# Pacing the record gathers on the GpSimd queue in the second layer's blend-and-count pass

A Trainium2 kernel in raw Bass, reviewed for correctness before it was run.

## The reference

~~~python
import numpy as np
import jax
import jax.numpy as jnp
def _softmax(x, axis=-1):
    return jax.nn.softmax(x, axis=axis)
def _gelu(x):
    return jax.nn.gelu(x, approximate=True)
def _silu(x):
    return jax.nn.silu(x)
def _sigmoid(x):
    return jax.nn.sigmoid(x)
def _layernorm(x, axis=-1, eps=1e-05):
    m = jnp.mean(x, axis=axis, keepdims=True)
    v = jnp.var(x, axis=axis, keepdims=True)
    return (x - m) / jnp.sqrt(v + eps)
def _scatter_add(tgt, idx, src, axis=0):
    return tgt.at[idx].add(src)
def _segment_sum(src, seg, n):
    return jax.ops.segment_sum(src, seg, n)
kernel_name = 'mk_gnn_preln_d4_gnn_r32_7301e0'
def setup_inputs(seed: int=0):
    np.random.seed(seed)
    _w = jnp.asarray
    def _rec_inputs():
        import jax
        import jax.numpy as jnp
        _gk = jax.random.key(seed)
        x = -0.0003713 + 1 * jax.random.normal(jax.random.fold_in(_gk, 1), (3125, 128), jnp.float32)
        src = jax.random.randint(jax.random.fold_in(_gk, 2), (50000,), 0, 3125, jnp.int32)
        dst = jnp.minimum((3125 * jax.random.uniform(jax.random.fold_in(_gk, 3), (50000,)) ** 2.0).astype(jnp.int32), 99999)
        _o = jnp.argsort(dst, stable=True)
        src = src[_o]
        dst = dst[_o]
        edge_weight = jax.random.uniform(jax.random.fold_in(_gk, 13), (50000,), jnp.float32, 0.0, 0.999999)
        return (x, src, dst, edge_weight)
    x, src, dst, edge_weight = _rec_inputs()
    def _L0_gnn_setup():
        import jax, jax.numpy as jnp
        import numpy as np
        N = 3125
        D = 128
        E = 50000
        H = 4
        ALPHA = 0.2
        key = jax.random.key(seed)
        k1, k2, k3 = jax.random.split(key, 3)
        inputs = jax.random.normal(k1, (N, D), dtype=jnp.float32)
        edge_index = jax.random.randint(k2, (2, E), 0, N, dtype=jnp.int32)
        W = jnp.ones((H, D), dtype=jnp.float32)
        stdv = 1.0 / np.sqrt(2.0 * D)
        a = jax.random.uniform(k3, (H, 2 * D), minval=-stdv, maxval=stdv, dtype=jnp.float32)
        return {'inputs': inputs, 'edge_index': edge_index, 'W': W, 'a': a}
    _L0_gnn_all = _L0_gnn_setup()
    _L0_gnn_in = {k: v for k, v in _L0_gnn_all.items() if k in ('W', 'a')}
    del _L0_gnn_all
    def _L1_gnn_setup():
        import jax, jax.numpy as jnp
        import numpy as np
        C = 1.0
        N_NODES = 3125
        N_EDGES = 18750
        D = 128
        EPS = 1e-15
        DEN_EPS = 1e-10
        def _artanh(x):
            return jnp.arctanh(jnp.clip(x, -1.0 + 1e-07, 1.0 - 1e-07))
        def _safe_norm(v):
            return jnp.clip(jnp.linalg.norm(v, axis=-1, keepdims=True), EPS)
        def expmap0(u, c):
            sc = jnp.sqrt(c)
            un = _safe_norm(u)
            return jnp.tanh(sc * un) * u / (sc * un)
        def logmap0(p, c):
            sc = jnp.sqrt(c)
            pn = _safe_norm(p)
            return _artanh(sc * pn) * p / (sc * pn)
        def mobius_scalar_mul(r, v, c):
            sc = jnp.sqrt(c)
            vn = _safe_norm(v)
            return jnp.tanh(r * _artanh(sc * vn)) * v / (sc * vn)
        def weighted_midpoint_spmm(x_hyp, c, rows, cols, vals):
            gamma = 2.0 / jnp.clip(1.0 - c * jnp.sum(x_hyp * x_hyp, axis=-1, keepdims=True), EPS)
            gx = gamma * x_hyp
            num = jax.ops.segment_sum(vals[:, None] * gx[cols], rows, num_segments=N_NODES)
            den = jax.ops.segment_sum(vals * (gamma[:, 0] - 1.0)[cols], rows, num_segments=N_NODES)[:, None]
            sign = jnp.where(den >= 0, 1.0, -1.0)
            den = sign * jnp.clip(jnp.abs(den), DEN_EPS)
            two_mean = num / den
            return mobius_scalar_mul(0.5, two_mean, c)
        key = jax.random.key(seed)
        k1, k2, k3, k4 = jax.random.split(key, 4)
        x = jax.random.normal(k1, (N_NODES, D), dtype=jnp.float32) * 0.05
        rows = jnp.sort(jax.random.randint(k2, (N_EDGES,), 0, N_NODES, dtype=jnp.int32))
        cols = jax.random.randint(k3, (N_EDGES,), 0, N_NODES, dtype=jnp.int32)
        vals = jax.random.uniform(k4, (N_EDGES,), dtype=jnp.float32)
        return {'x': x, 'rows': rows, 'cols': cols, 'vals': vals}
    _L1_gnn_all = _L1_gnn_setup()
    _L1_gnn_in = {k: v for k, v in _L1_gnn_all.items() if k in ()}
    del _L1_gnn_all
    def _L2_gnn_setup():
        import jax, jax.numpy as jnp
        import numpy as np
        ALPHA = 0.2
        EPS = 1e-16
        def gat_layer(x, W, a, src, dst, n_nodes, concat):
            h = x @ W
            f = h.shape[-1]
            s_src = h @ a[:f]
            s_dst = h @ a[f:]
            score = s_src[src] + s_dst[dst]
            edge_e = jnp.exp(-jax.nn.leaky_relu(score, ALPHA))
            rowsum = jax.ops.segment_sum(edge_e, src, num_segments=n_nodes)
            msg = jax.ops.segment_sum(edge_e[:, None] * h[dst], src, num_segments=n_nodes)
            h_prime = msg / (rowsum[:, None] + EPS)
            return jax.nn.elu(h_prime) if concat else h_prime
        key = jax.random.key(seed)
        ks = jax.random.split(key, 6)
        N, E = (3125, 100000)
        nfeat, nhid, nout, nheads = (128, 64, 128, 8)
        x = jax.random.normal(ks[0], (N, nfeat), jnp.float32)
        edge_index = jax.random.randint(ks[1], (2, E), 0, N)
        W1 = jax.random.normal(ks[2], (nheads, nfeat, nhid), jnp.float32) * (1.0 / np.sqrt(nfeat))
        a1 = jax.random.normal(ks[3], (nheads, 2 * nhid), jnp.float32) * 0.1
        W2 = jax.random.normal(ks[4], (nheads * nhid, nout), jnp.float32) * (1.0 / np.sqrt(nheads * nhid))
        a2 = jax.random.normal(ks[5], (2 * nout,), jnp.float32) * 0.1
        return {'x': x, 'edge_index': edge_index, 'W1': W1, 'a1': a1, 'W2': W2, 'a2': a2}
    _L2_gnn_all = _L2_gnn_setup()
    _L2_gnn_in = {k: v for k, v in _L2_gnn_all.items() if k in ('W1', 'a1', 'W2', 'a2')}
    del _L2_gnn_all
    def _L3_gnn_setup():
        import jax, jax.numpy as jnp
        import numpy as np
        N_NODES = 3125
        N_HYPEREDGES = 30000
        N_INC = 9375
        IN_CH = 128
        HID = 256
        OUT_CH = 128
        EPS = 1e-05
        def _hconv(x, node_idx, he_idx, W, b):
            x = x @ W
            ones = jnp.ones((node_idx.shape[0],), x.dtype)
            d = jax.ops.segment_sum(ones, node_idx, num_segments=N_NODES)
            bd = jax.ops.segment_sum(ones, he_idx, num_segments=N_HYPEREDGES)
            Dinv = jnp.where(d > 0, 1.0 / jnp.maximum(d, 1.0), 0.0)
            Binv = jnp.where(bd > 0, 1.0 / jnp.maximum(bd, 1.0), 0.0)
            he = jax.ops.segment_sum(x[node_idx], he_idx, num_segments=N_HYPEREDGES) * Binv[:, None]
            out = jax.ops.segment_sum(he[he_idx], node_idx, num_segments=N_NODES) * Dinv[:, None]
            return out + b
        def _bn(x, g, be):
            m = x.mean(axis=0)
            v = x.var(axis=0)
            return (x - m) * jax.lax.rsqrt(v + EPS) * g + be
        key = jax.random.key(seed)
        ks = jax.random.split(key, 14)
        x = jax.random.normal(ks[0], (N_NODES, IN_CH), jnp.float32)
        node_idx = jax.random.randint(ks[1], (N_INC,), 0, N_NODES)
        he_idx = jax.random.randint(ks[2], (N_INC,), 0, N_HYPEREDGES)
        edge = jnp.stack([node_idx, he_idx], axis=0)
        s1 = 1.0 / np.sqrt(IN_CH)
        s2 = 1.0 / np.sqrt(HID)
        return {'x': x, 'edge': edge, 'W1': jax.random.normal(ks[3], (IN_CH, HID), jnp.float32) * s1, 'b1': jnp.zeros((HID,), jnp.float32), 'g1': jnp.ones((HID,), jnp.float32), 'be1': jnp.zeros((HID,), jnp.float32), 'W2': jax.random.normal(ks[4], (HID, HID), jnp.float32) * s2, 'b2': jnp.zeros((HID,), jnp.float32), 'g2': jnp.ones((HID,), jnp.float32), 'be2': jnp.zeros((HID,), jnp.float32), 'W3': jax.random.normal(ks[5], (HID, OUT_CH), jnp.float32) * s2, 'b3': jnp.zeros((OUT_CH,), jnp.float32)}
    _L3_gnn_all = _L3_gnn_setup()
    _L3_gnn_in = {k: v for k, v in _L3_gnn_all.items() if k in ('W1', 'b1', 'g1', 'be1', 'W2', 'b2', 'g2', 'be2', 'W3', 'b3')}
    del _L3_gnn_all
    return {'x': x, 'src': src, 'dst': dst, 'edge_weight': edge_weight, 'L0_gnn_W': _L0_gnn_in['W'], 'L0_gnn_a': _L0_gnn_in['a'], 'L2_gnn_W1': _L2_gnn_in['W1'], 'L2_gnn_a1': _L2_gnn_in['a1'], 'L2_gnn_W2': _L2_gnn_in['W2'], 'L2_gnn_a2': _L2_gnn_in['a2'], 'L3_gnn_W1': _L3_gnn_in['W1'], 'L3_gnn_b1': _L3_gnn_in['b1'], 'L3_gnn_g1': _L3_gnn_in['g1'], 'L3_gnn_be1': _L3_gnn_in['be1'], 'L3_gnn_W2': _L3_gnn_in['W2'], 'L3_gnn_b2': _L3_gnn_in['b2'], 'L3_gnn_g2': _L3_gnn_in['g2'], 'L3_gnn_be2': _L3_gnn_in['be2'], 'L3_gnn_W3': _L3_gnn_in['W3'], 'L3_gnn_b3': _L3_gnn_in['b3']}
def reference(x, src, dst, edge_weight, L0_gnn_W, L0_gnn_a, L2_gnn_W1, L2_gnn_a1, L2_gnn_W2, L2_gnn_a2, L3_gnn_W1, L3_gnn_b1, L3_gnn_g1, L3_gnn_be1, L3_gnn_W2, L3_gnn_b2, L3_gnn_g2, L3_gnn_be2, L3_gnn_W3, L3_gnn_b3):
    import jax
    import jax.numpy as jnp
    def _L0_gnn_ref(inputs, edge_index, W, a):
        import jax, jax.numpy as jnp
        import numpy as np
        N = 3125
        D = 128
        E = 50000
        H = 4
        ALPHA = 0.2
        src, dst = (edge_index[0], edge_index[1])
        outs = []
        for hd in range(H):
            h = inputs * W[hd]
            s_src = h @ a[hd, :D]
            s_dst = h @ a[hd, D:]
            logits = s_src[src] + s_dst[dst]
            e = jnp.exp(jax.nn.leaky_relu(logits, ALPHA))
            rowsum = jax.ops.segment_sum(e, src, num_segments=N)
            agg = jax.ops.segment_sum(e[:, None] * h[dst], src, num_segments=N)
            h_prime = agg / rowsum[:, None]
            outs.append(jax.nn.elu(h_prime))
        return jnp.mean(jnp.stack(outs, axis=-1), axis=-1)
    def _L1_gnn_ref(x, rows, cols, vals):
        import jax, jax.numpy as jnp
        import numpy as np
        C = 1.0
        N_NODES = 3125
        N_EDGES = 18750
        D = 128
        EPS = 1e-15
        DEN_EPS = 1e-10
        def _artanh(x):
            return jnp.arctanh(jnp.clip(x, -1.0 + 1e-07, 1.0 - 1e-07))
        def _safe_norm(v):
            return jnp.clip(jnp.linalg.norm(v, axis=-1, keepdims=True), EPS)
        def expmap0(u, c):
            sc = jnp.sqrt(c)
            un = _safe_norm(u)
            return jnp.tanh(sc * un) * u / (sc * un)
        def logmap0(p, c):
            sc = jnp.sqrt(c)
            pn = _safe_norm(p)
            return _artanh(sc * pn) * p / (sc * pn)
        def mobius_scalar_mul(r, v, c):
            sc = jnp.sqrt(c)
            vn = _safe_norm(v)
            return jnp.tanh(r * _artanh(sc * vn)) * v / (sc * vn)
        def weighted_midpoint_spmm(x_hyp, c, rows, cols, vals):
            gamma = 2.0 / jnp.clip(1.0 - c * jnp.sum(x_hyp * x_hyp, axis=-1, keepdims=True), EPS)
            gx = gamma * x_hyp
            num = jax.ops.segment_sum(vals[:, None] * gx[cols], rows, num_segments=N_NODES)
            den = jax.ops.segment_sum(vals * (gamma[:, 0] - 1.0)[cols], rows, num_segments=N_NODES)[:, None]
            sign = jnp.where(den >= 0, 1.0, -1.0)
            den = sign * jnp.clip(jnp.abs(den), DEN_EPS)
            two_mean = num / den
            return mobius_scalar_mul(0.5, two_mean, c)
        x_hyp = expmap0(x, C)
        x_hyp_agg = weighted_midpoint_spmm(x_hyp, C, rows, cols, vals)
        x_euc_agg = logmap0(x_hyp_agg, C)
        return x_euc_agg
    def _L2_gnn_ref(x, edge_index, W1, a1, W2, a2):
        import jax, jax.numpy as jnp
        import numpy as np
        ALPHA = 0.2
        EPS = 1e-16
        def gat_layer(x, W, a, src, dst, n_nodes, concat):
            h = x @ W
            f = h.shape[-1]
            s_src = h @ a[:f]
            s_dst = h @ a[f:]
            score = s_src[src] + s_dst[dst]
            edge_e = jnp.exp(-jax.nn.leaky_relu(score, ALPHA))
            rowsum = jax.ops.segment_sum(edge_e, src, num_segments=n_nodes)
            msg = jax.ops.segment_sum(edge_e[:, None] * h[dst], src, num_segments=n_nodes)
            h_prime = msg / (rowsum[:, None] + EPS)
            return jax.nn.elu(h_prime) if concat else h_prime
        N = x.shape[0]
        src, dst = (edge_index[0], edge_index[1])
        deg = jax.ops.segment_sum(jnp.ones(src.shape[0], jnp.float32), src, num_segments=N)
        heads = [gat_layer(x, W1[i], a1[i], src, dst, N, True) for i in range(W1.shape[0])]
        x_ = jnp.concatenate(heads, axis=1)
        h = gat_layer(x_, W2, a2, src, dst, N, False)
        h = jnp.where((deg == 0.0)[:, None], x, h)
        return jax.nn.elu(h)
    def _L3_gnn_ref(x, edge, W1, b1, g1, be1, W2, b2, g2, be2, W3, b3):
        import jax, jax.numpy as jnp
        import numpy as np
        N_NODES = 3125
        N_HYPEREDGES = 30000
        N_INC = 9375
        IN_CH = 128
        HID = 256
        OUT_CH = 128
        EPS = 1e-05
        def _hconv(x, node_idx, he_idx, W, b):
            x = x @ W
            ones = jnp.ones((node_idx.shape[0],), x.dtype)
            d = jax.ops.segment_sum(ones, node_idx, num_segments=N_NODES)
            bd = jax.ops.segment_sum(ones, he_idx, num_segments=N_HYPEREDGES)
            Dinv = jnp.where(d > 0, 1.0 / jnp.maximum(d, 1.0), 0.0)
            Binv = jnp.where(bd > 0, 1.0 / jnp.maximum(bd, 1.0), 0.0)
            he = jax.ops.segment_sum(x[node_idx], he_idx, num_segments=N_HYPEREDGES) * Binv[:, None]
            out = jax.ops.segment_sum(he[he_idx], node_idx, num_segments=N_NODES) * Dinv[:, None]
            return out + b
        def _bn(x, g, be):
            m = x.mean(axis=0)
            v = x.var(axis=0)
            return (x - m) * jax.lax.rsqrt(v + EPS) * g + be
        node_idx = edge[0]
        he_idx = edge[1]
        h = _bn(jax.nn.relu(_hconv(x, node_idx, he_idx, W1, b1)), g1, be1)
        h = _bn(jax.nn.relu(_hconv(h, node_idx, he_idx, W2, b2)), g2, be2)
        h = jax.nn.relu(_hconv(h, node_idx, he_idx, W3, b3))
        return h
    edge_index = jnp.stack([src, dst])
    h = jnp.maximum(_layernorm(x, axis=-1), 0.0)
    x = x + _L0_gnn_ref(h, edge_index, L0_gnn_W, L0_gnn_a)
    h = jnp.maximum(_layernorm(x, axis=-1), 0.0)
    x = x + _L1_gnn_ref(h, src, dst, edge_weight)
    h = jnp.maximum(_layernorm(x, axis=-1), 0.0)
    x = x + _L2_gnn_ref(h, edge_index, L2_gnn_W1, L2_gnn_a1, L2_gnn_W2, L2_gnn_a2)
    h = jnp.maximum(_layernorm(x, axis=-1), 0.0)
    x = x + _L3_gnn_ref(h, edge_index, L3_gnn_W1, L3_gnn_b1, L3_gnn_g1, L3_gnn_be1, L3_gnn_W2, L3_gnn_b2, L3_gnn_g2, L3_gnn_be2, L3_gnn_W3, L3_gnn_b3)
    return x
_drawn_inputs = setup_inputs
def setup_inputs(seed=0):
    import zlib
    import numpy as np
    out = dict(_drawn_inputs(seed))
    spreads = {'L0_gnn_W': (1.0, 0.2),
     'L3_gnn_b1': (0.0, 0.1),
     'L3_gnn_g1': (1.0, 0.6),
     'L3_gnn_be1': (0.0, 0.267),
     'L3_gnn_b2': (0.0, 0.289),
     'L3_gnn_g2': (1.0, 0.6),
     'L3_gnn_be2': (0.0, 0.1),
     'L3_gnn_b3': (0.0, 0.1)}
    factors = {'edge_weight': 26.537, 'L2_gnn_a1': 2.945, 'L2_gnn_a2': 30.507}
    for name, (base, spread) in spreads.items():
        noise = np.random.default_rng([zlib.crc32(name.encode()), seed]).standard_normal(out[name].shape)
        drawn = base * np.exp(spread * noise) if base else spread * noise
        out[name] = jnp.asarray(drawn.astype(out[name].dtype))
    for name, factor in factors.items():
        out[name] = (out[name] * factor).astype(out[name].dtype)
    return out
~~~

## The kernel before

This version passed the check below.

Parts that the change does not touch are left out, as marked.

~~~python
from contextlib import ExitStack
import concourse.bass as bass
from concourse import mybir
F32 = mybir.dt.float32
F16 = mybir.dt.float16
BF16 = mybir.dt.bfloat16
I32 = mybir.dt.int32
ALU = mybir.AluOpType
ACT = mybir.ActivationFunctionType
AX = mybir.AxisListType
P = 128
N = 3125
D = 128
E = 50000
NB = -(-N // P)
NP = NB * P
ET = -(-E // P)
ETP = 512
BJ = 32
IH = P // BJ
IL = NP // IH
BLOCKS = NP // BJ
GROUP = 10
NO_NODE = 4000.0
class Ctx:
# ... lines 26 to 31 left out
    def sb(self, name, shape, dt=F32):
        return self.stack.enter_context(self.nc.sbuf_tensor(f"{self.stage}_{name}", shape, dt))
    def ps(self, name, shape=(P, 512), dt=F32):
        return self.stack.enter_context(self.nc.psum_tensor(f"{self.stage}_{name}", list(shape), dt))
# ... lines 36 to 41 left out
    def sem(self, name):
        self.sems.append(self.nc.alloc_semaphore(f"{self.stage}_{name}"))
# ... lines 44 to 241 left out
HIGH_BITS = -4096
TANH_ONE = 7.99881172180175781
# ... lines 244 to 262 left out
class Division:
    GROUP = 5
    GROUPS = NB // GROUP
# ... lines 266 to 389 left out
def scores_once(nc, K, h, w_all, w_col, a_col, s_col, d_col, s_rows, y, passed, table, listed, rec_dram):
    heads = w_col.shape[1]
    LANES, RING, STRIPS = 8, 4, 7
    with ExitStack() as stack:
# ... lines 394 to 396 left out
        HALF = NP // 2
# ... lines 398 to 564 left out
IN_FLIGHT = 4
PUT_EARLY, PUT_BEFORE = 48, 102
SLOT_ROWS = 416
SLOTS = SLOT_ROWS * P
MOST_PASSES = -(-(E + ET) // SLOT_ROWS)
LOAD_ROWS = SLOT_ROWS // 4
GROUP_E = 8
GROUPS_E = 49
ROUND_MAGIC = 12582912.0
TOP_DEGREE = 4000.0
RECORD = 4 * (D + 1) + 4
RECORD_GROUP = 5
KEY_STEP = 4096.0
# ... lines 578 to 635 left out
def count_before(nc, K):
    RING = 3
    BANKS = 4
    SPAN = (GROUP_E + 1) * NB
# ... lines 640 to 698 left out
def order_nodes(nc, K, row_dram):
    ON_DVE = 12
# ... lines 701 to 852 left out
    for t in range(first, end):
        lanes = min(P, E - t * P)
        if t % IN_FLIGHT == 0 and t:
            wait_landed(pool, listed, t)
        pool.indirect_dma_start(table, bass.IndirectOffsetOnAxis(ap=K["place"][0:lanes, t:t + 1], axis=0),
                                K["record"][0:lanes, t, :], None).then_inc(listed[t % IN_FLIGHT], 16)
def blank_table(nc, K, table):
    n_passes = nc.values_load(K["passes"][0:1, 0:1], min_val=1, max_val=MOST_PASSES)
    with nc.Fori(0, n_passes) as turn:
        with ExitStack() as stack:
            blanked = Ctx(nc, stack, "blank").sem("blanked")
            with nc.Block() as block:
                @block.sync
                def _(sp):
                    blank = K["zero"].bitcast(I32)[0:LOAD_ROWS, 0:2 * P]
                    sp.dma_start(slot_rows(table, turn), blank.unsqueeze(1).to_broadcast([LOAD_ROWS, 4, 2 * P])).then_inc(blanked, 16)
                    sp.wait_ge(blanked, 16)
        end_pass(nc)
def place_edges(nc, K, x_dram, table, listed):
    EQUAL, FOUND = 3, 3
    with ExitStack() as stack:
        c = Ctx(nc, stack, "place")
        earlier = c.sb("earlier", [P, 4, P], F16)
        ident16 = c.sb("ident16", [P, P], F16)
        same = c.sb("same", [P, EQUAL, 4, P], F16)
        picked = c.sb("picked", [P, 2, GROUP_E, 2, NB])
        place = c.sb("place", [P, 2, GROUP_E, 2])
        p_equal = [c.ps(f"p_equal{k}") for k in range(EQUAL)]
        p_found = [c.ps(f"p_found{k}") for k in range(FOUND)]
        begun, v, equal, masked, found, taken = (c.sem(n) for n in ("begun", "v", "equal", "masked", "found", "taken"))
        placed, zeroed, gathered = c.sem("placed"), c.sem("zeroed"), c.lanes("gathered")
        x = K["x"]
        block = stack.enter_context(nc.Block())
        tiles = GROUPS_E * GROUP_E
        def low_of(t):
            return K["low_wide"][:, t * P:(t + 1) * P]
        @block.gpsimd
        def _(pool):
            pool.memset(earlier[:, :, :], 0.0).then_inc(begun, 1)
            pool.wait_ge(begun, 1)
            pool.affine_select(out=earlier[:, :, :], in_=earlier[:, :, :], compare_op=ALU.is_ge, fill=-1.0,
                               base=-1, pattern=[[0, 4], [1, P]], channel_multiplier=-1).then_inc(begun, 1)
            pool.memset(x[:, NB - 1, :], 0.0).then_inc(zeroed, 1)
            pool.wait_ge(zeroed, 1)
            for b in range(NB):
                if b % IN_FLIGHT == 0 and b:
                    wait_landed(pool, gathered, b)
                pool.indirect_dma_start(x[:, b, :], None, x_dram, bass.IndirectOffsetOnAxis(ap=K["order"][:, b:b + 1], axis=0),
                                        bounds_check=N - 1, oob_is_err=False).then_inc(gathered[b % IN_FLIGHT], 16)
            for g in range(PUT_EARLY // GROUP_E):
                pool.wait_ge(placed, g + 1)
                put_records(pool, K, table, g * GROUP_E, (g + 1) * GROUP_E, listed)
            wait_landed(pool, gathered, NB)
        @block.vector
        def _(dve):
            step = Chain(dve, v)
            step(dve.tensor_copy(ident16[:, :], K["ident"][:, :]))
            for g in range(GROUPS_E):
                dve.wait_ge(found, g + 1)
                hot = K["block"][:, g * GROUP_E:(g + 1) * GROUP_E, :].unsqueeze(2).to_broadcast([P, GROUP_E, 2, NB])
                view = p_found[g % FOUND][:, 0:GROUP_E * 2 * NB].rearrange("p (t a b) -> p t a b", a=2, b=NB)
                step(dve.tensor_tensor(picked[:, g % 2, :, :, :], view, hot, ALU.mult))
                dve.sem_inc(taken, 1)
                step(dve.tensor_reduce(place[:, g % 2, :, :], picked[:, g % 2, :, :, :], AX.X, ALU.add))
                step(dve.scalar_tensor_tensor(K["place"][:, g * GROUP_E:(g + 1) * GROUP_E], place[:, g % 2, :, 0], float(P),
                                              place[:, g % 2, :, 1], ALU.mult, ALU.add))
                dve.sem_inc(placed, 1)
        @block.tensor
        def _(pe):
            def compare(q):
                if q >= EQUAL:
                    pe.wait_ge(masked, q - EQUAL + 1)
                bank = p_equal[q % EQUAL]
                pe.matmul(bank[:, :], ident16[:, :], earlier[:, :, :].rearrange("p a b -> p (a b)"), start=True, stop=True)
                for i in range(4):
                    last = add_product(pe, bank[:, i * P:(i + 1) * P], low_of(4 * q + i), low_of(4 * q + i))
                last.then_inc(equal, 1)
            def look_up(q):
                g, half = q // 2, q % 2
                bank = p_found[g % FOUND]
                if half == 0:
                    if g >= FOUND:
                        pe.wait_ge(taken, g - FOUND + 1)
                    clear(pe, K, bank, GROUP_E * 2 * NB)
                for i in range(4):
                    t, at = 4 * q + i, (half * 4 + i) * 2 * NB
                    add_product(pe, bank[:, at:at + 2 * NB], low_of(t), K["home"][:, g, :, :].rearrange("p a b -> p (a b)"))
                    add_product(pe, bank[:, at:at + NB], low_of(t), K["before"][:, g, half * 4 + i, :])
                pe.wait_ge(masked, q + 1)
                for i in range(4):
                    t, at = 4 * q + i, (half * 4 + i) * 2 * NB
                    last = add_product(pe, bank[:, at:at + NB], same[:, q % EQUAL, i, :], K["block"][:, t, :])
                if half == 1:
                    last.then_inc(found, 1)
            pe.wait_ge(begun, 2)
            pe.wait_ge(v, 1)
            compare(0)
            for q in range(tiles // 4):
                if q + 1 < tiles // 4:
                    compare(q + 1)
                look_up(q)
        @block.scalar
        def _(act):
            for q in range(tiles // 4):
                act.wait_ge(equal, q + 1)
                if q >= EQUAL:
                    act.wait_ge(found, (q - EQUAL) // 2 + 1)
                act.activation(same[:, q % EQUAL, :, :].rearrange("p a b -> p (a b)"), p_equal[q % EQUAL][:, :], ACT.Relu).then_inc(masked, 1)
PARTS = ((0, 9), (9, 8), (17, 8))
def broadcast(ap, count=P):
    return ap.unsqueeze(0).to_broadcast([count] + list(ap.shape))
def load_nodes(nc, K, x_dram):
    with ExitStack() as stack:
        c = Ctx(nc, stack, "load")
        zeroed, padded, loaded = c.sem("zeroed"), c.sem("padded"), c.sem("loaded")
        x = K["x"]
        tail = N - (NB - 1) * P
        block = stack.enter_context(nc.Block())
        @block.gpsimd
        def _(pool):
            pool.memset(K["zero"][:, :], 0.0)
            pool.memset(K["ident"][:, :], 0.0).then_inc(padded, 1)
            pool.memset(x[:, NB - 1, :], 0.0).then_inc(zeroed, 1)
            pool.memset(K["pad"][:, :], 0.0).then_inc(padded, 1)
            pool.wait_ge(padded, 2)
            pool.affine_select(out=K["ident"][:, :], in_=K["ident"][:, :], compare_op=ALU.not_equal, fill=1.0,
                               base=0, pattern=[[-1, P]], channel_multiplier=1)
            pool.affine_select(out=K["pad"][:, :], in_=K["pad"][:, :], compare_op=ALU.is_ge, fill=1.0,
                               base=N - 1, pattern=[[-P, NB]], channel_multiplier=-1)
        @block.sync
        def _(sp):
            sp.dma_start(x[:, 0:NB - 1, :], x_dram[0:(NB - 1) * P, :].rearrange("(b p) f -> p b f", p=P)).then_inc(loaded, 16)
            sp.wait_ge(zeroed, 1)
            sp.dma_start(x[0:tail, NB - 1, :], x_dram[(NB - 1) * P:N, :]).then_inc(loaded, 16)
            sp.wait_ge(loaded, 32)
def ball_points(nc, K, feat, h, gam):
    with ExitStack() as stack:
        c = Ctx(nc, stack, "ball")
        big = [c.sb(f"big{k}", [P, NB, D])[:, :, :] for k in range(6)]
        acc = c.sb("acc", [P, NB, 16])
        norm, th, s2 = c.sb("norm", [P, NB]), c.sb("th", [P, NB]), c.sb("s2", [P, NB])
        cols = [c.sb(f"col{k}", [P, NB]) for k in range(5)]
        v, a = c.sem("v"), c.sem("a")
        marks = []
        division = Division(c, h[:, :, :], norm, cols[0:3], big)
        block = stack.enter_context(nc.Block())
        def wide(t):
            return t[:, :].unsqueeze(2).to_broadcast([P, NB, D])
        @block.vector
        def _(dve):
            step = Chain(dve, v)
            step(dve.tensor_tensor(big[0], h[:, :, :], h[:, :, :], ALU.mult))
            sum_by_windows(step, dve, big[0], acc, s2)
            marks.append(step.n)
            dve.wait_ge(a, 1)
            root_once(step, dve, norm, s2, cols)
            step(dve.tensor_scalar(norm[:, :], norm[:, :], 1e-15, None, ALU.max))
            step(dve.tensor_scalar(cols[0][:, :], norm[:, :], 20.0, None, ALU.min))
            marks.append(step.n)
            dve.wait_ge(a, 3)
            near, e, m = cols[0][:, :], cols[1][:, :], cols[2][:, :]
            step(dve.tensor_scalar(e, e, 1.0, None, ALU.add))
            step(dve.reciprocal(e, e))
            step(dve.tensor_scalar(e, e, -2.0, 1.0, ALU.mult, ALU.add))
            step(dve.tensor_tensor(e, e, th[:, :], ALU.subtract))
            step(dve.scalar_tensor_tensor(m, near, 1.0, e, ALU.is_ge, ALU.mult))
            step(dve.tensor_tensor(th[:, :], th[:, :], m, ALU.add))
            step(dve.scalar_tensor_tensor(th[:, :], norm[:, :], TANH_ONE, th[:, :], ALU.is_ge, ALU.max))
            step(dve.tensor_tensor(h[:, :, :], h[:, :, :], wide(th), ALU.mult))
            division.on_vector(step, dve)
            step(dve.tensor_tensor(big[0], h[:, :, :], h[:, :, :], ALU.mult))
            sum_by_lanes(step, dve, big[0], acc, s2)
            step(dve.tensor_scalar(s2[:, :], s2[:, :], -1.0, 1.0, ALU.mult, ALU.add))
            step(dve.tensor_scalar(s2[:, :], s2[:, :], 1e-15, None, ALU.max))
            step(dve.reciprocal(gam[:, :], s2[:, :]))
            step(dve.tensor_scalar(gam[:, :], gam[:, :], 2.0, None, ALU.mult))
            step(dve.tensor_scalar(feat[:, :, 0, D], gam[:, :], -1.0, None, ALU.add))
        @block.scalar
        def _(act):
            act.wait_ge(v, marks[0])
            act.activation(norm[:, :], s2[:, :], ACT.Sqrt).then_inc(a, 1)
            act.wait_ge(v, marks[1])
            act.activation(th[:, :], norm[:, :], ACT.Tanh).then_inc(a, 1)
            act.activation(cols[1][:, :], cols[0][:, :], ACT.Exp, scale=2.0).then_inc(a, 1)
            division.on_scalar(act)
def blend_and_count(nc, c, table, rec_dram, ct_dram, K, passed, sums, turn):
    PART, PARTS_KEPT, LAG = 8, 13, 3
    KEPT = PART * PARTS_KEPT
    RING, BANKS = 8, 2
    HALF = GROUP // 2
    BANK = 512
    stat, mov = c.sb("stat", [P, RING, P], BF16), c.sb("mov", [P, RING, IL], BF16)
    gap = c.sb("gap", [P, RING, P], BF16)
    cst = c.sb("cst", [P, 2, HALF, IL], F16)
    raw, row_f = c.sb("raw", [LOAD_ROWS, 4, 2 * P], I32), c.sb("row_f", [LOAD_ROWS, 2, 4, P])
    live, weight = c.sb("live", [P, SLOT_ROWS]), c.sb("weight", [P, SLOT_ROWS])
    here, ends = c.sb("here", [PARTS3, SLOT_ROWS], BF16), c.sb("ends", [PARTS3, SLOT_ROWS])
    slot, when_i = c.sb("slot", [P, SLOT_ROWS], I32), c.sb("when_i", [P, SLOT_ROWS], I32)
    when, chunk_row = c.sb("when", [P, SLOT_ROWS]), c.sb("chunk_row", [1, SLOT_ROWS], I32)
    got = c.sb("got", [P, KEPT, D + 1])
    count = [c.ps(f"count{k}", (P, 2 * BANK)) for k in range(BANKS)]
    p_slot, p_weight, p_reach, p_chunk = c.ps("p_slot"), c.ps("p_weight"), c.ps("p_reach"), c.ps("p_chunk")
    loaded, v, turned, sought, ready, counting = (c.sem(n) for n in ("loaded", "v", "turned", "sought", "ready", "counting"))
    gathered = [c.gather_sem(f"gathered{k}") for k in range(PARTS_KEPT)]
    mov_ready, gap_ready, stat_ready, slot_free = c.sem("mov_ready"), c.sem("gap_ready"), c.sem("stat_ready"), c.sem("slot_free")
    sum_free = c.sem("sum_free")
    saved, added = [c.sem("saved0"), c.sem("saved1")], c.sem("added")
    ct_v = ct_dram.rearrange("(b p l) -> p b l", p=P, l=IL)
    ranges = K["range"]
    def counter(eng, name):
        reg = eng.alloc_register(name)
        eng.reg_mov(reg, 0)
        return reg
    def slot_of(eng, reg):
        n = eng.snap(reg, min_val=0, max_val=BLOCKS * ET)
        return n, eng.snap(n % RING, min_val=0, max_val=RING - 1)
    def at_slot(ring, slot):
        return ring[:, bass.ds(slot, 1), :].rearrange("p a b -> p (a b)")
    with nc.Block() as block:
        @block.gpsimd
        def _(pool):
            pool.iota(when_i[:, :], [[1, SLOT_ROWS]], base=0, channel_multiplier=0).then_inc(counting, 1)
            pool.wait_ge(ready, 1)
            for t in range(SLOT_ROWS):
                part = t // PART
                if t % PART == 0 and part >= PARTS_KEPT:
                    pool.wait_ge(added, (part - PARTS_KEPT + 1) * PART)
                pool.indirect_dma_start(got[:, t % KEPT, :], None, rec_dram,
                                        bass.IndirectOffsetOnAxis(ap=slot[:, t:t + 1], axis=0)).then_inc(gathered[part % PARTS_KEPT], 16)
        @block.vector
        def _(dve):
            step = Chain(dve, v)
            dve.wait_ge(counting, 1)
            step(dve.tensor_scalar(when[:, :], when_i[:, :], passed[:, 0:1], None, ALU.add))
            step(dve.tensor_scalar(ends[:, :], when[0:PARTS3, :], K["ends"][:, 1:2], None, ALU.is_lt))
            step(dve.scalar_tensor_tensor(here[:, :], when[0:PARTS3, :], K["ends"][:, 0:1], ends[:, :], ALU.is_ge, ALU.mult))
            dve.wait_ge(loaded, 16)
            pairs = raw[:, :, :].rearrange("p q (l w) -> p q l w", w=2)
            step(dve.tensor_copy(row_f[:, 0, :, :], pairs[:, :, :, 0]))
            step(dve.tensor_copy(row_f[:, 1, :, :], pairs.bitcast(F32)[:, :, :, 1]))
            dve.sem_inc(sought, 1)
            dve.wait_ge(turned, 1)
            step(dve.tensor_tensor(live[:, :], p_reach[:, 0:SLOT_ROWS], when[:, :], ALU.is_gt))
            step(dve.tensor_tensor(slot[:, :], p_slot[:, 0:SLOT_ROWS], live[:, :], ALU.mult))
            dve.sem_inc(ready, 1)
            step(dve.tensor_tensor(weight[:, :], p_weight[:, 0:SLOT_ROWS], live[:, :], ALU.mult))
            step(dve.tensor_copy(chunk_row[:, :], p_chunk[0:1, 0:SLOT_ROWS]))
            step(dve.tensor_scalar(passed[:, :], passed[:, :], float(SLOT_ROWS), None, ALU.add))
            made = counter(dve, "made")
            tiles = range_registers(dve)
            regs = [dve.alloc_register(f"row_chunk{k}") for k in range(PART)]
            def add_row(t):
                part = t // PART
                if t % PART == 0:
                    dve.wait_ge(gathered[part % PARTS_KEPT], 16 * PART * (part // PARTS_KEPT + 1))
                    dve.reg_load(regs, chunk_row[0:1, t:t + PART])
                at_chunk = dve.snap(regs[t % PART], min_val=0, max_val=NB - 1)
                out = sums[:, t % 2, bass.ds(at_chunk, 1), :].rearrange("p a f -> p (a f)")
                if t >= 2:
                    dve.wait_ge(added, t - 1)
                dve.scalar_tensor_tensor(out, got[:, t % KEPT, :], weight[:, t:t + 1], out, ALU.mult, ALU.add).then_inc(added, 1)
            def rows_by(b):
                return max(0, b - LAG) * SLOT_ROWS // BLOCKS
            for b in range(BLOCKS):
                if b % GROUP == 0:
                    load_ranges(dve, ranges, tiles, b // GROUP)
                with dve.Fori(*tiles_of(dve, tiles, b)) as t:
                    n, at = slot_of(dve, made)
                    dve.wait_ge(slot_free, n + 1)
                    dve.tensor_scalar(at_slot(mov, at), K["iota_low"][:, :], K["low"][:, bass.ds(t, 1)], None, ALU.is_equal).then_inc(mov_ready, 1)
                    dve.reg_add(made, made, 1)
                for t in range(rows_by(b), rows_by(b + 1)):
                    add_row(t)
            for t in range(rows_by(BLOCKS), SLOT_ROWS):
                add_row(t)
            dve.wait_ge(added, SLOT_ROWS)
        @block.scalar
        def _(act):
            act.preload_act_table(ACT.Relu)
            act.copy(at_slot(gap, RING - 1), K["zero"][:, 0:P]).then_inc(gap_ready, 1)
            matched = counter(act, "matched")
            visits = [counter(act, f"visits{k}") for k in range(2)]
            tiles = range_registers(act)
            def take(b):
                half, k = b // HALF % 2, b % HALF
                before = b // HALF // 2
                if k == 0 and before >= 1:
                    act.wait_ge(saved[half], 16 * before)
                act.wait_ge(slot_free, act.snap(visits[b % 2], min_val=1, max_val=BLOCKS * ET) + RING)
                pair = count[b % BANKS][:, :].rearrange("p (a l) -> p a l", l=BANK)[:, :, 0:IL // 2]
                act.copy(cst[:, half, k, :].rearrange("p (a l) -> p a l", a=2), pair).then_inc(sum_free, 1)
            def narrow_of_the_last(n):
                before = act.snap((n + RING - 1) % RING, min_val=0, max_val=RING - 1)
                act.wait_ge(gap_ready, n + 1)
                act.activation(at_slot(stat, before), at_slot(gap, before), ACT.Relu, bias=1.0, scale=-1.0).then_inc(stat_ready, 1)
            for b in range(BLOCKS):
                if b % GROUP == 0:
                    load_ranges(act, ranges, tiles, b // GROUP)
                ids = K["iota_ten"][:, b % GROUP * P:(b % GROUP + 1) * P]
                with act.Fori(*tiles_of(act, tiles, b)) as t:
                    n, at = slot_of(act, matched)
                    act.wait_ge(mov_ready, n + 1)
                    act.activation(at_slot(gap, at), ids, ACT.Abs, bias=K["offset"][:, b // GROUP, bass.ds(t, 1)]).then_inc(gap_ready, 1)
                    narrow_of_the_last(n)
                    act.reg_add(matched, matched, 1)
                act.reg_mov(visits[b % 2], matched)
                if b >= 1:
                    take(b - 1)
            narrow_of_the_last(act.snap(matched, min_val=1, max_val=BLOCKS * ET))
            take(BLOCKS - 1)
        @block.tensor
        def _(pe):
            pe.wait_ge(sought, 1)
            for part, out in ((0, p_slot), (1, p_weight)):
                for q in range(4):
                    pe.transpose(out[:, q * LOAD_ROWS:(q + 1) * LOAD_ROWS], row_f[:, part, q, :], K["ident"][0:LOAD_ROWS, 0:LOAD_ROWS])
            pe.matmul(p_reach[:, 0:SLOT_ROWS], K["reach_rows"][:, :], here[:, :], start=True, stop=True)
            pe.matmul(p_chunk[0:1, 0:SLOT_ROWS], K["number"][:, :], here[:, :], start=True, stop=True).then_inc(turned, 1)
            used = counter(pe, "used")
            tiles = range_registers(pe)
            pe.sem_inc(slot_free, RING)
            def visit(banks, first):
                n, at = slot_of(pe, used)
                pe.wait_ge(stat_ready, n + 2)
                moving = at_slot(mov, at)
                pe.matmul(banks[0], at_slot(stat, at), moving[:, 0:IL // 2], start=first, stop=True, skip_group_check=True)
                pe.matmul(banks[1], at_slot(stat, at), moving[:, IL // 2:IL], start=first, stop=True, skip_group_check=True).then_inc(slot_free, 1)
                pe.reg_add(used, used, 1)
            for b in range(BLOCKS):
                if b % GROUP == 0:
                    load_ranges(pe, ranges, tiles, b // GROUP)
                if b >= BANKS:
                    pe.wait_ge(sum_free, b - BANKS + 1)
                banks = [count[b % BANKS][:, k * BANK:k * BANK + IL // 2] for k in range(2)]
                first, end = tiles_of(pe, tiles, b)
                visit(banks, True)
                with pe.Fori(first + 1, end):
                    visit(banks, False)
        @block.sync
        def _(sp):
            sp.dma_start(raw[:, :, :], slot_rows(table, turn)).then_inc(loaded, 16)
            for q in range(BLOCKS // HALF):
                sp.wait_ge(sum_free, (q + 1) * HALF)
                sp.dma_start(ct_v[:, q * HALF:(q + 1) * HALF, :], cst[:, q % 2, :, :]).then_inc(saved[q % 2], 16)
            for k in range(2):
                sp.wait_ge(saved[k], BLOCKS // HALF // 2 * 16)
def add_midpoints(nc, K, sums):
    top = 1.0 - 1e-7
    with ExitStack() as stack:
        c = Ctx(nc, stack, "log")
        sq, pt = c.sb("sq", [P, NB, D]), c.sb("pt", [P, NB, D])
        cols = {n: c.sb(n, [P, NB]) for n in ("den", "sign", "n2", "norm", "u", "w", "t", "inv", "lg")}
        v, a = c.sem("v"), c.sem("a")
        x = K["x"]
        block = stack.enter_context(nc.Block())
        def wide(t):
            return t.unsqueeze(2).to_broadcast([P, NB, D])
        @block.vector
        def _(dve):
            step = Chain(dve, v)
            den, sign, n2, norm, u, w, t, inv, lg = (cols[n][:, :] for n in cols)
            waited = [0]
            def scalar_done():
                waited[0] += 1
                dve.wait_ge(a, waited[0])
            def two_artanh(z):
                step(dve.tensor_scalar(u, z, top, None, ALU.min))
                step(dve.tensor_scalar(w, u, -1.0, 1.0, ALU.mult, ALU.add))
                step(dve.reciprocal(w, w))
                step(dve.tensor_scalar(u, u, 1.0, None, ALU.add))
                step(dve.tensor_tensor(u, u, w, ALU.mult))
                scalar_done()
            first = sums[:, 0, :, :]
            step(dve.tensor_tensor(first, first, sums[:, 1, :, :], ALU.add))
            step(dve.tensor_copy(den, first[:, :, D]))
            step(dve.tensor_scalar(sign, den, 0.0, None, ALU.is_ge))
            step(dve.tensor_scalar(sign, sign, 2.0, -1.0, ALU.mult, ALU.add))
            step(dve.tensor_tensor(den, den, sign, ALU.mult))
            step(dve.tensor_scalar(den, den, 1e-10, None, ALU.max))
            step(dve.reciprocal(den, den))
            step(dve.tensor_tensor(den, den, sign, ALU.mult))
            step(dve.tensor_tensor(pt[:, :, :], first[:, :, 0:D], wide(den), ALU.mult))
            step(dve.tensor_tensor(sq[:, :, :], pt[:, :, :], pt[:, :, :], ALU.mult))
            step(dve.tensor_reduce(n2, sq[:, :, :], AX.X, ALU.add))
            scalar_done()
            step(dve.tensor_scalar(norm, norm, 1e-15, None, ALU.max))
            two_artanh(norm)
            step(dve.tensor_scalar(t, lg, 0.25, None, ALU.mult))
            scalar_done()
            step(dve.reciprocal(inv, norm))
            step(dve.tensor_tensor(inv, inv, t, ALU.mult))
            step(dve.tensor_tensor(pt[:, :, :], pt[:, :, :], wide(inv), ALU.mult))
            step(dve.tensor_tensor(sq[:, :, :], pt[:, :, :], pt[:, :, :], ALU.mult))
            step(dve.tensor_reduce(n2, sq[:, :, :], AX.X, ALU.add))
            scalar_done()
            step(dve.tensor_scalar(norm, norm, 1e-15, None, ALU.max))
            two_artanh(norm)
            step(dve.reciprocal(inv, norm))
            step(dve.scalar_tensor_tensor(inv, lg, 0.5, inv, ALU.mult, ALU.mult))
            step(dve.tensor_tensor(pt[:, :, :], pt[:, :, :], wide(inv), ALU.mult))
            step(dve.tensor_tensor(x[:, :, :], x[:, :, :], pt[:, :, :], ALU.add))
        @block.scalar
        def _(act):
            n2, norm, u, t, lg = (cols[n][:, :] for n in ("n2", "norm", "u", "t", "lg"))
            for at, out, src, func in ((11, norm, n2, ACT.Sqrt), (17, lg, u, ACT.Ln), (18, t, t, ACT.Tanh),
                                       (23, norm, n2, ACT.Sqrt), (29, lg, u, ACT.Ln)):
                act.wait_ge(v, at)
                act.activation(out, src, func).then_inc(a, 1)
def second_layer(nc, K, src, dst, range_dram, table, rec_dram, ct_dram):
    with ExitStack() as stack:
        c = Ctx(nc, stack, "second")
        h, feat = c.sb("h", [P, NB, D]), c.sb("feat", [P, NB, 1, D + 1])
        sums, passed = c.sb("sums", [P, 2, NB, D + 1]), c.sb("passed", [P, 1])
        layer_norm_once(nc, K, h[:, :, :], "norm1")
        gam = c.sb("gam", [P, NB])
        ball_points(nc, K, feat, h, gam)
        with ExitStack() as inner:
            ci = Ctx(nc, inner, "built")
            K.update(key=ci.sb("key", [P, 512]), low=ci.sb("low", [P, 512]), ones=ci.sb("ones", [P, P]),
                     iota_low=ci.sb("iota_low", [P, IL], F16), iota_ten=ci.sb("iota_ten", [P, GROUP * P]),
                     offset=ci.sb("offset", [P, BLOCKS // GROUP, ET]), range=ci.sb("range", [1, 512], I32))
            prepare_edges(nc, src, dst, range_dram, K, h, gam, feat, sums, passed, rec_dram)
            end_layer(nc)
            n_passes = nc.values_load(K["passes"][0:1, 0:1], min_val=1, max_val=MOST_PASSES)
            with nc.Fori(0, n_passes) as turn:
                with ExitStack() as s:
                    blend_and_count(nc, Ctx(nc, s, "blend"), table, rec_dram, ct_dram, K, passed, sums, turn)
                end_pass(nc)
        add_midpoints(nc, K, sums)
def exp_once(step, dve, t, scale, out, tmp):
# ... lines 1283 to 1377 left out
def sum_neighbours(nc, c, table, rec_dram, K, s_rows, passed, y, turn):
    SETS, ROWS = 13, SLOT_ROWS // 13
    PARTS = 4
    PART = ROWS // PARTS
    HELD = 8
    ON_ACT = 3
    FIRST_EXP = 12
# ... lines 1385 to 1678 left out
def project_heads(nc, K, h, w, wa, rows, s_col, s_rows, rec_dram, h_dram):
    _, heads, F = w.shape
    WIDTH = heads * (F + 1)
# ... lines 1682 to 1760 left out
def attend_rows(nc, c, table, rec_dram, ct_dram, cs_dram, K, s_rows, passed, own, y, turn):
    heads, F1 = y.shape[2], y.shape[3]
    WIDTH = heads * F1
    BUFS, ROWS = 3, 13
    SETS = SLOT_ROWS // ROWS
    ON_ACT = 2
    G, LAG = 5, 4
    TURNS, FIRST_FLIP = G * NB, 6
# ... lines 1769 to 1956 left out
def close_heads(nc, K, y, w2_dram, a2_dram, row3_dram):
    heads, F = y.shape[2], y.shape[3] - 1
    chunks = heads * F // P
    LAG, SPLITS = 2, 3
# ... lines 1961 to 2062 left out
def attend_last(nc, K, h_dram, back_dram, row3_dram, ct_dram):
    RING, TRAIL, BACK = 6, 5, 28
    WIDE = PARTS[0][1] * P
# ... lines 2066 to 2238 left out
SPLIT = 16.0
STRIPS = 7
# ... lines 2241 to 2258 left out
def fourth_layer(nc, K, ct_dram, cs_dram, row_dram, p_dram, out_dram):
    RING = 10
    TAIL = N - (NB - 1) * P
    with ExitStack() as stack:
# ... lines 2263 to 2295 left out
        WEIGHTS = 16 * 10
# ... lines 2297 to 2639 left out
def gnn_kernel(nc, x, src, dst, edge_weight, l0_w, l0_a, l2_w1, l2_a1, l2_w2, l2_a2, w1, b1, g1, be1, w2, b2, g2, be2, w3, b3, out):
    def scratch(name, size, dt):
        return nc.dram_tensor(name, [size], dt).ap()
# ... lines 2643 to 2645 left out
    rec = nc.dram_tensor("rec", [NP, RECORD], F32).ap()
    rec1 = nc.dram_tensor("rec1", [NP, D + 1], F32).ap()
    table = nc.dram_tensor("table", [MOST_PASSES * SLOTS, 2], I32).ap()
    h2 = nc.dram_tensor("h2", [NP, D], F32).ap()
    back = nc.dram_tensor("back", [NP, 2 * D], F32).ap()
    row3 = nc.dram_tensor("row3", [NP, D + 3], F32).ap()
    rec2 = nc.dram_tensor("rec2", [NP, 8 * (D // 2 + 1) + 8], F32).ap()
    low, key = scratch("low", 4 * P * P, F16), scratch("key", NP, F32)
    with ExitStack() as stack:
        c = Ctx(nc, stack, "kept")
        K = {"x": c.sb("x", [P, NB, D]), "pad": c.sb("pad", [P, NB]), "zero": c.sb("zero", [P, 512], BF16),
# ... lines 2657 to 2669 left out
_INS = ["x", "src", "dst", "edge_weight", "L0_gnn_W", "L0_gnn_a", "L2_gnn_W1", "L2_gnn_a1", "L2_gnn_W2", "L2_gnn_a2",
        "L3_gnn_W1", "L3_gnn_b1", "L3_gnn_g1", "L3_gnn_be1", "L3_gnn_W2", "L3_gnn_b2", "L3_gnn_g2", "L3_gnn_be2",
        "L3_gnn_W3", "L3_gnn_b3"]
def kernel(**inputs):
# ... lines 2674 to 2678 left out
    for name in _INS:
# ... lines 2680 to 2683 left out
        args.append(nc.dram_tensor(f"in_{name}_dram", a.shape, mybir.dt.from_np(a.dtype), kind="ExternalInput").ap())
    args.append(nc.dram_tensor("out_0_dram", (N, D), F32, kind="ExternalOutput").ap())
# ... lines 2686 to 2689 left out
~~~

## The change

The blend-and-count pass fetches 416 rows of node records per pass with indirect DMAs issued back to back from GpSimd. This version adds a tiny scratch tile, `pause`, and clears it on the same queue after each gather. The small memset spaces the gathers out beside the Vector and Scalar work of the pass. The data flow and all semaphore counts stay as they were.

~~~diff
--- before.py
+++ after.py
@@ -1049,8 +1049,9 @@
     here, ends = c.sb("here", [PARTS3, SLOT_ROWS], BF16), c.sb("ends", [PARTS3, SLOT_ROWS])
     slot, when_i = c.sb("slot", [P, SLOT_ROWS], I32), c.sb("when_i", [P, SLOT_ROWS], I32)
     when, chunk_row = c.sb("when", [P, SLOT_ROWS]), c.sb("chunk_row", [1, SLOT_ROWS], I32)
     got = c.sb("got", [P, KEPT, D + 1])
+    pause = c.sb("pause", [P, 4])
     count = [c.ps(f"count{k}", (P, 2 * BANK)) for k in range(BANKS)]
     p_slot, p_weight, p_reach, p_chunk = c.ps("p_slot"), c.ps("p_weight"), c.ps("p_reach"), c.ps("p_chunk")
     loaded, v, turned, sought, ready, counting = (c.sem(n) for n in ("loaded", "v", "turned", "sought", "ready", "counting"))
     gathered = [c.gather_sem(f"gathered{k}") for k in range(PARTS_KEPT)]
@@ -1078,8 +1079,9 @@
                 if t % PART == 0 and part >= PARTS_KEPT:
                     pool.wait_ge(added, (part - PARTS_KEPT + 1) * PART)
                 pool.indirect_dma_start(got[:, t % KEPT, :], None, rec_dram,
                                         bass.IndirectOffsetOnAxis(ap=slot[:, t:t + 1], axis=0)).then_inc(gathered[part % PARTS_KEPT], 16)
+                pool.memset(pause[:, :], 0.0)
         @block.vector
         def _(dve):
             step = Chain(dve, v)
             dve.wait_ge(counting, 1)
~~~

## The check

The check is the build for the chip, then a run in the instruction-level simulator with its race detector on. The run must end, and the outputs must be finite and agree with the reference within bounds. The ways it can end:

A. it passes
B. a data race: two accesses to the same memory (SBUF, PSUM or DRAM) that nothing orders, a PSUM bank conflict among them
C. a semaphore race: a wait that different increments can meet, or an increment or clear that is not ordered with a wait and can change what the wait sees
D. deadlock or hang: instructions wait on each other for ever, whether the build finds the cycle, the simulator stops, or the run times out
E. NaN or inf turns up in an output or on the way
F. wrong values: finite, but they differ from the reference by more than the check allows
G. a read of memory that was never written or still holds another tile's data, or an access out of bounds
H. the build refuses the kernel: no space, an operand or instruction that the hardware rules do not allow, or a check of the builder such as low-precision accumulation
I. the chip stops the program with an error

## The review, before the run

The change adds one SBUF tensor, `pause = c.sb("pause", [P, 4])`, and one instruction per trip of the `for t in range(SLOT_ROWS)` loop, `pool.memset(pause[:, :], 0.0)`. It adds no semaphore, wait, PSUM use or DMA.

**Space.**
- The blend tensors listed come to about 107,232 bytes per partition, of which `got` is 104·129·4 = 53,664.
- The second layer's own tensors (`h`, `feat`, `sums`, `offset`, `iota_ten` and the rest) add about 80,620.
- The visible kept tensors, mainly `x`, add roughly 14,400, which gives about 202,300.
- The Trainium skill's SBUF page gives about 208 KiB usable, or 212,992 bytes. The hidden kept tensors take an unknown share of the remaining 10.7 KB.
- `pause` needs 16 bytes, perhaps 32 after padding. A failure would need the old version to have fitted almost to the byte.

**Operand legality.** This is an fp32 memset on GpSimd into SBUF, at 128 partitions and unit step. The kernel already issues such memsets on this engine.

**Semaphores.**
- The memset carries no `then_inc`, so `gathered`, `added` and `counting` keep their counts.
- Each `gathered[k]` still receives 8·16 = 128 per part. Its reuse 13 parts later is still behind `pool.wait_ge(added, (part - PARTS_KEPT + 1) * PART)`.
- DVE still waits for `16 * PART * (part // PARTS_KEPT + 1)`.

**Deadlock.** The memset waits on nothing. It only delays the next gather, and no other engine waits on `pause`. DVE's `add_row` may stall longer on `gathered`, but Pool's own wait is for rows 13 parts back, so no cycle forms.

**Existing buffers.**
- `got[:, t % KEPT, :]` is refilled only after DVE has consumed the earlier rows, as before.
- `slot` is written before `ready` and read only by the gathers.
- `when_i` is untouched.
- Slower Pool issue changes no happens-before edge.

**Lifetime.** `pause` lives in the pass's `ExitStack`, and nothing reads it. The last memset has no completion count, so the block's end must cover it. `load_nodes` already relies on that: `pool.memset(K["zero"][:, :], 0.0)` and both `affine_select` calls carry no increment, yet later blocks use the results. `end_pass` also stands between trips of `turn`.

**Uninitialised reads and numerics.** `pause` is never read, and no value in the output path changes.

**Least trusted place.** All 416 memsets write the same 16 bytes of every partition, and no semaphore orders one against the next. Within a part of 8, Pool waits on nothing between trips, and the first 13 parts have no wait at all. If the race detector treats two in-flight writes from one engine as unordered, it reports write-after-write at the second trip.

The arguments that it is ordered are these:
- The skill's GPSIMD page says core k serves the same 16 partitions of every instruction and starts the next one when its share of the last is done. The hazard named there is a read of partitions that a different core wrote. A repeated memset of the same region keeps every byte on one core, in program order.
- The old version already depends on some same-engine order. ACT reads `gap` slot 7 in `narrow_of_the_last` for n = 0 and overwrites it at n = 7 with no wait on that read itself. PE accumulates into one bank with no waits.

The same-engine waits `begun`, `padded` and `added` at `t - 1` all guard a read of freshly written data. None of these three guards a pure overwrite. No visible line proves that the detector accepts write-after-write on Pool, so real doubt remains.

Chances: A 0.57, B 0.37, C 0.01, D 0.01, E 0.005, F 0.005, G 0.01, H 0.015, I 0.005.

Forecast: A

## The result

The version failed with a data race.

~~~text
RaceCondition: Single-core race (core 0)
WRITE(blend_pause) without proper synchronization with prior op WRITE(blend_pause) which is Pool instruction #929, but this WRITE is only synchronized with Pool instructions through #927.
Prior Instruction I-18789 :  PL Memset out=[dt.float32@blend_pause_set:[[4, 128], [1, 4]]] mode=Const constant=0 
Current Instruction I-18793 :  PL Memset out=[dt.float32@blend_pause_set:[[4, 128], [1, 4]]] mode=Const constant=0 
~~~

## The repair

A later version passed the same check. Against the failing version:

~~~diff
--- before.py
+++ after.py
@@ -1044,19 +1044,19 @@
     stat, mov = c.sb("stat", [P, RING, P], BF16), c.sb("mov", [P, RING, IL], BF16)
     gap = c.sb("gap", [P, RING, P], BF16)
     cst = c.sb("cst", [P, 2, HALF, IL], F16)
     raw, row_f = c.sb("raw", [LOAD_ROWS, 4, 2 * P], I32), c.sb("row_f", [LOAD_ROWS, 2, 4, P])
     live, weight = c.sb("live", [P, SLOT_ROWS]), c.sb("weight", [P, SLOT_ROWS])
     here, ends = c.sb("here", [PARTS3, SLOT_ROWS], BF16), c.sb("ends", [PARTS3, SLOT_ROWS])
     slot, when_i = c.sb("slot", [P, SLOT_ROWS], I32), c.sb("when_i", [P, SLOT_ROWS], I32)
     when, chunk_row = c.sb("when", [P, SLOT_ROWS]), c.sb("chunk_row", [1, SLOT_ROWS], I32)
     got = c.sb("got", [P, KEPT, D + 1])
-    pause = c.sb("pause", [P, 4])
+    pause, paused = c.sb("pause", [P, 4]), c.sem("paused")
     count = [c.ps(f"count{k}", (P, 2 * BANK)) for k in range(BANKS)]
     p_slot, p_weight, p_reach, p_chunk = c.ps("p_slot"), c.ps("p_weight"), c.ps("p_reach"), c.ps("p_chunk")
     loaded, v, turned, sought, ready, counting = (c.sem(n) for n in ("loaded", "v", "turned", "sought", "ready", "counting"))
     gathered = [c.gather_sem(f"gathered{k}") for k in range(PARTS_KEPT)]
     mov_ready, gap_ready, stat_ready, slot_free = c.sem("mov_ready"), c.sem("gap_ready"), c.sem("stat_ready"), c.sem("slot_free")
     sum_free = c.sem("sum_free")
     saved, added = [c.sem("saved0"), c.sem("saved1")], c.sem("added")
     ct_v = ct_dram.rearrange("(b p l) -> p b l", p=P, l=IL)
     ranges = K["range"]
@@ -1074,19 +1074,20 @@
         def _(pool):
             pool.iota(when_i[:, :], [[1, SLOT_ROWS]], base=0, channel_multiplier=0).then_inc(counting, 1)
             pool.wait_ge(ready, 1)
             for t in range(SLOT_ROWS):
                 part = t // PART
                 if t % PART == 0 and part >= PARTS_KEPT:
                     pool.wait_ge(added, (part - PARTS_KEPT + 1) * PART)
                 pool.indirect_dma_start(got[:, t % KEPT, :], None, rec_dram,
                                         bass.IndirectOffsetOnAxis(ap=slot[:, t:t + 1], axis=0)).then_inc(gathered[part % PARTS_KEPT], 16)
-                pool.memset(pause[:, :], 0.0)
+                pool.memset(pause[:, :], 0.0).then_inc(paused, 1)
+                pool.wait_ge(paused, t + 1)
         @block.vector
         def _(dve):
             step = Chain(dve, v)
             dve.wait_ge(counting, 1)
             step(dve.tensor_scalar(when[:, :], when_i[:, :], passed[:, 0:1], None, ALU.add))
             step(dve.tensor_scalar(ends[:, :], when[0:PARTS3, :], K["ends"][:, 1:2], None, ALU.is_lt))
             step(dve.scalar_tensor_tensor(here[:, :], when[0:PARTS3, :], K["ends"][:, 0:1], ends[:, :], ALU.is_ge, ALU.mult))
             dve.wait_ge(loaded, 16)
             pairs = raw[:, :, :].rearrange("p q (l w) -> p q l w", w=2)
~~~

## Which parts matter

Each of these was run through the same check:

- only the part of the repair at lines 1053 to 1053 (from `pause = c.sb("pause", [P, 4])`) of the failing version: failed with a data race, as before

## Why

The fault is the added line `pool.memset(pause[:, :], 0.0)` in the loop `for t in range(SLOT_ROWS)`. Each of the 416 trips writes the same tile, 4 fp32 values on 128 partitions. The memset raises no semaphore, and nothing in the loop waits for its completion. Both ops in the tool's report are `PL Memset` on `blend_pause`, both write the pattern `[[4, 128], [1, 4]]`, and both write the constant 0.

Consider what a memset can wait on before it overwrites the tile. The loop's only wait is `pool.wait_ge(added, (part - PARTS_KEPT + 1) * PART)`. It runs only where `t % PART == 0 and part >= PARTS_KEPT`, so it first runs at t = 13·8 = 104 and then once in eight trips. Trips 0 to 103 have no wait. The gather between two memsets raises `gathered`, but that counts the DMA's landing and not the memset. Nothing therefore tells Pool that one memset has finished before the next starts. At t = 1 the second write already lacks an ordering against the first.

The message says this in its own terms. The prior write is Pool instruction #929, and the current write is synchronised with Pool only through #927. A chain of that kind exists in the code. The `iota` raises `counting`, DVE waits for it and later runs `dve.sem_inc(ready, 1)`, and Pool runs `pool.wait_ge(ready, 1)`. That chain vouches for the `iota` and nothing after it. If #927 is the `iota` and #928 the first gather, then #929 is the first memset. The numbering is not shown, so this reading fits but is not settled. The trip that the two instruction ids belong to is not settled either.

Two lines of the repair remove the fault. `pool.memset(pause[:, :], 0.0).then_inc(paused, 1)` ties a count to the memset's completion. `pool.wait_ge(paused, t + 1)` holds Pool until that count arrives. Only this memset raises `paused`. After trip t the count is t + 1, so the wait can be met only once memset t is done, and memset t + 1 comes after it. The waits need the count to begin again in each pass, as those on `added` do. Where that reset happens stands in lines left out.

The declaration `pause, paused = c.sb("pause", [P, 4]), c.sem("paused")` only supplies the semaphore. With that line alone the check failed with a data race as before, so the increment and the wait in the loop decide. The increment without the wait was not run.

The repair orders the writes for real; it does not merely hide them from the checker. It also changes the pacing, since Pool now sits out each memset before the next gather. No output depended on the order: `pause` is never read and every write stores 0.0. Leaving out `pause` and the memset gives the version before the change, which passed. Giving each trip its own columns of `pause` would remove the overlap within a pass too (not run).

## On a chip

Harm to the output is not expected. `pause` is never read and every write stores 0.0, and the Trainium skill's GPSIMD Engine Reference says each core serves the same partitions in every instruction and takes its instructions in turn, naming as the hazard a read of what another core wrote. This rests on that page and on the code; no chip run is shown.

## The review in hindsight

The review found the exact place. It wrote that if the detector treats such writes as unordered, "it reports write-after-write at the second trip", gave B 0.37, and still chose A.

The step that went wrong is the case for order: "A repeated memset of the same region keeps every byte on one core, in program order." That argues what the hardware would do. For these Pool writes the check asked for an order shown by waits.

The precedents offered were of another kind. ACT on `gap` slot 7 is a read followed by a write, and PE's repeated writes are matmul accumulation. Neither shows two plain writes by a non-PE engine with no wait between them.

The visible passing code pointed the other way. ACT's rewrite of a `gap` slot lies behind `act.wait_ge(gap_ready, n + 1)`, which counts the earlier write. DVE's rewrite of a `mov` slot lies behind `dve.wait_ge(slot_free, n + 1)`. Even Pool's in-place `affine_select` on `earlier` waits for `begun`. In the loops of one pass as printed, the new memset is the only repeated plain overwrite by a non-PE engine with no such path.

The checks of space, counts, deadlock and numerics agree with the result, which names the memset pair alone.

## What to carry to other kernels

When an instruction is added to a loop in code that is synchronised by hand, check its write against its own write of the trip before. The race detector here refused two Pool memsets to the same bytes, with the same value, in a tile nobody reads. Program order on Pool did not satisfy it, while a completion count with a wait on it before the next write did. Declaring the semaphore orders nothing until an instruction raises it and a wait uses it.
